# LayerNorm, causal RoPE attention and top-1 expert layer with residual

A Trainium2 kernel in raw Bass, and a series of changes to it. Each change is traced through the code, then its result is given.

The kernel runs one software-pipelined loop over 128 units, each a batch and a pair of heads, and each of the four compute engines walks the same `units` with its own `unit(u)`. TensorE forms QKV, scores, values, expert and output products; in all but the values product, float32 operands are split into a high and a low part and multiplied by the three `TERMS`. ScalarE and VectorE evacuate PSUM, GpSimd rotates and scales q and k, and the sync queue moves inputs, weights and results. Three one-bank tensors `ps_g` are shared by many producers; `bank` makes TensorE wait on the semaphore counts stored when the bank was last handed out. All other order between engines comes from counting semaphores such as `s_qkv`, `s_v`, `s_products` and `s_inv`, and `own` orders dependent VectorE instructions.

## The reference

~~~python
import numpy as np
import jax
import jax.numpy as jnp
def _softmax(x, axis=-1):
    return jax.nn.softmax(x, axis=axis)
def _gelu(x):
    return jax.nn.gelu(x, approximate=True)
def _silu(x):
    return jax.nn.silu(x)
def _sigmoid(x):
    return jax.nn.sigmoid(x)
def _layernorm(x, axis=-1, eps=1e-05):
    m = jnp.mean(x, axis=axis, keepdims=True)
    v = jnp.var(x, axis=axis, keepdims=True)
    return (x - m) / jnp.sqrt(v + eps)
def _scatter_add(tgt, idx, src, axis=0):
    return tgt.at[idx].add(src)
def _segment_sum(src, seg, n):
    return jax.ops.segment_sum(src, seg, n)
kernel_name = 'mk_prb_d1_jaxref_r4_1e84d6'
def setup_inputs(seed: int=0):
    np.random.seed(seed)
    _w = jnp.asarray
    def _L0_attn_setup():
        import jax, jax.numpy as jnp
        import numpy as np
        N_HEADS = 16
        HEAD_DIM = 64
        ROPE_THETA = 10000.0
        EPS = 1e-06
        def _rmsnorm(x, w):
            rms = jnp.sqrt(jnp.mean(jnp.square(x), axis=-1, keepdims=True) + EPS)
            return x / rms * w
        def _rope(x, cos, sin):
            x1, x2 = jnp.split(x, 2, axis=-1)
            return jnp.concatenate([x1 * cos - x2 * sin, x1 * sin + x2 * cos], axis=-1)
        key = jax.random.key(seed)
        ks = jax.random.split(key, 3)
        B, T, C = (2, 512, 256)
        x = jax.random.normal(ks[0], (B, T, C), dtype=jnp.float32)
        wqkv = jax.random.normal(ks[1], (3 * N_HEADS * HEAD_DIM, C), dtype=jnp.float32) * C ** (-0.5)
        wo = jax.random.normal(ks[2], (C, N_HEADS * HEAD_DIM), dtype=jnp.float32) * (N_HEADS * HEAD_DIM) ** (-0.5)
        q_norm_w = jnp.ones((HEAD_DIM,), dtype=jnp.float32)
        k_norm_w = jnp.ones((HEAD_DIM,), dtype=jnp.float32)
        return {'x': x, 'wqkv': wqkv, 'wo': wo, 'q_norm_w': q_norm_w, 'k_norm_w': k_norm_w}
    _L0_attn_in = _L0_attn_setup()
    def _L0_ffn_setup():
        import jax, jax.numpy as jnp
        import numpy as np
        B, S, H, E = (2, 2048, 256, 8)
        SCALE = 0.5
        key = jax.random.key(seed)
        k1, k2 = jax.random.split(key)
        x = jax.random.normal(k1, (B, S, H), dtype=jnp.float32)
        gate_w = jax.random.normal(k2, (E, H), dtype=jnp.float32) * 0.02
        coeff = SCALE * (1.0 + 0.05 * jnp.arange(E, dtype=jnp.float32))
        expert_w = coeff[:, None, None] * jnp.eye(H, dtype=jnp.float32)
        return {'x': x, 'gate_w': gate_w, 'expert_w': expert_w}
    _L0_ffn_in = _L0_ffn_setup()
    _d = {'L0_attn_x': _L0_attn_in['x'], 'L0_attn_wqkv': _L0_attn_in['wqkv'], 'L0_attn_wo': _L0_attn_in['wo'], 'L0_attn_q_norm_w': _L0_attn_in['q_norm_w'], 'L0_attn_k_norm_w': _L0_attn_in['k_norm_w'], 'L0_ffn_gate_w': _L0_ffn_in['gate_w'], 'L0_ffn_expert_w': _L0_ffn_in['expert_w']}
    _x0 = _d['L0_attn_x']
    _d['L0_attn_x'] = jax.random.normal(jax.random.fold_in(jax.random.key(seed), 1), (16, 512, 256), dtype=_x0.dtype)
    del _x0
    return _d
def reference(L0_attn_x, L0_attn_wqkv, L0_attn_wo, L0_attn_q_norm_w, L0_attn_k_norm_w, L0_ffn_gate_w, L0_ffn_expert_w):
    def _L0_attn_ref(x, wqkv, wo, q_norm_w, k_norm_w):
        import jax, jax.numpy as jnp
        import numpy as np
        N_HEADS = 16
        HEAD_DIM = 64
        ROPE_THETA = 10000.0
        EPS = 1e-06
        def _rmsnorm(x, w):
            rms = jnp.sqrt(jnp.mean(jnp.square(x), axis=-1, keepdims=True) + EPS)
            return x / rms * w
        def _rope(x, cos, sin):
            x1, x2 = jnp.split(x, 2, axis=-1)
            return jnp.concatenate([x1 * cos - x2 * sin, x1 * sin + x2 * cos], axis=-1)
        B, T, C = x.shape
        H, D = (N_HEADS, HEAD_DIM)
        qkv = jnp.einsum('btc,oc->bto', x, wqkv)
        q, k, v = jnp.split(qkv, 3, axis=-1)
        def to_heads(t):
            return t.reshape(B, T, H, D).transpose(0, 2, 1, 3)
        q, k, v = (to_heads(q), to_heads(k), to_heads(v))
        q = _rmsnorm(q, q_norm_w)
        k = _rmsnorm(k, k_norm_w)
        inv_freq = 1.0 / ROPE_THETA ** (jnp.arange(0, D, 2, dtype=jnp.float32) / D)
        freqs = jnp.arange(T, dtype=jnp.float32)[:, None] * inv_freq
        cos, sin = (jnp.cos(freqs), jnp.sin(freqs))
        q = _rope(q, cos, sin)
        k = _rope(k, cos, sin)
        scale = D ** (-0.5)
        attn = jnp.einsum('bhtd,bhsd->bhts', q, k) * scale
        causal = jnp.tril(jnp.ones((T, T), dtype=bool))
        attn = jnp.where(causal, attn, -jnp.inf)
        attn = jax.nn.softmax(attn.astype(jnp.float32), axis=-1).astype(q.dtype)
        out = jnp.einsum('bhts,bhsd->bhtd', attn, v)
        out = out.transpose(0, 2, 1, 3).reshape(B, T, H * D)
        return jnp.einsum('bte,ce->btc', out, wo)
    def _L0_ffn_ref(x, gate_w, expert_w):
        import jax, jax.numpy as jnp
        import numpy as np
        B, S, H, E = (2, 2048, 256, 8)
        SCALE = 0.5
        scores = jnp.einsum('bsh,eh->bse', x, gate_w)
        chosen = jnp.argmax(scores, axis=-1)
        onehot = jax.nn.one_hot(chosen, gate_w.shape[0], dtype=x.dtype)
        expert_out = jnp.einsum('bsh,efh->bsef', x, expert_w)
        return x + jnp.einsum('bsef,bse->bsf', expert_out, onehot)
    x = L0_attn_x
    xn = _layernorm(x, axis=-1)
    x = x + _L0_attn_ref(xn, L0_attn_wqkv, L0_attn_wo, L0_attn_q_norm_w, L0_attn_k_norm_w) + _L0_ffn_ref(xn, L0_ffn_gate_w, L0_ffn_expert_w)
    return x
_drawn_inputs = setup_inputs
def setup_inputs(seed=0):
    import zlib
    import numpy as np
    out = dict(_drawn_inputs(seed))
    spreads = {'L0_attn_q_norm_w': (1.0, 0.6), 'L0_attn_k_norm_w': (1.0, 0.6)}
    factors = {}
    for name, (base, spread) in spreads.items():
        noise = np.random.default_rng([zlib.crc32(name.encode()), seed]).standard_normal(out[name].shape)
        drawn = base * np.exp(spread * noise) if base else spread * noise
        out[name] = jnp.asarray(drawn.astype(out[name].dtype))
    for name, factor in factors.items():
        out[name] = (out[name] * factor).astype(out[name].dtype)
    return out
~~~

## The kernel

This version passes the check below.

~~~python
from contextlib import ExitStack
import numpy as np
import concourse.bass as bass
from concourse import mybir
from concourse.alu_op_type import AluOpType as ALU
ACT = mybir.ActivationFunctionType
AX = mybir.AxisListType
F32 = mybir.dt.float32
F32R = mybir.dt.float32r
BF16 = mybir.dt.bfloat16
U32 = mybir.dt.uint32
P = 128
HEADS = 16
D = 64
HEADS_OF_PAIR = 2
PAIRS = HEADS // HEADS_OF_PAIR
SCALE = D ** -0.5
RMS_EPS = 1e-6
LN_EPS = 1e-5
MASKED = -1e30
TERMS = ((0, 0), (0, 1), (1, 0))
ITEMS = (1, 3, 2, 0)
QKV_BANKS = (0, 1, 2, 0)
INV_BANK = 1
EXPERT_BANKS = (2, 0, 1, 2)
KT_BANK, QT_BANK, PROJ_BANK = 0, 1, 2
XT_BANKS = (0, 1)
KT_BANK_XT, QT_BANK_XT, PROJ_BANK_XT = 2, 0, 1
STATS_PAIR = 5
XT_PAIR = 6
START_PAIR = 7
class Seen:
    def __init__(self, eng):
        self.eng, self.n = eng, {}
    def __call__(self, sem, by=1):
        self.n[sem] = self.n.get(sem, 0) + by
        return self.n[sem]
def block_program(nc, x, wqkv_t, wo_t, norm_w, rope_cos, rope_sin, expert_t, out):
    B, T, C = x.shape
    NT = T // P
    NC = C // P
    E = expert_t.shape[2]
    PW = 2 * D
    U = B * PAIRS
    assert PW == P and E == PAIRS and C == 2 * P and T == 512
    x_rows = x.rearrange("b (t p) c -> b p t c", p=P)
    out_rows = out.rearrange("b (t p) c -> b p t c", p=P)
    with ExitStack() as ctx:
        def sb(name, shape, dt=F32):
            return ctx.enter_context(nc.sbuf_tensor(name, shape, dt))
        def sem(name):
            return ctx.enter_context(nc.semaphore(name))
        w_qkv = sb("w_qkv", [P, 2, NC, E + PAIRS * 3 * PW], F32R)
        w_exp = sb("w_exp", [P, 2, NC, E, C], F32R)
        w_out = sb("w_out", [P, 2, PAIRS, C], F32R)
        t_cos = sb("t_cos", [P, NT, 2, D])
        t_sin = sb("t_sin", [P, NT, 2, D])
        nw = sb("nw", [P, 2, D])
        ident = sb("ident", [P, P])
        ident_b = sb("ident_b", [P, P], BF16)
        mask_b = sb("mask_b", [P, P], BF16)
        expert_no = sb("expert_no", [P, E])
        expert_no_i = sb("expert_no_i", [P, E], mybir.dt.int32)
        neg_half = sb("neg_half", [P, 2, 4])
        xin = sb("xin", [P, NT, C])
        xn = sb("xn", [P, NT, C])
        acc = sb("acc", [P, 2, NT, C])
        xn_t = sb("xn_t", [P, 2, 2, NC, T], F32R)
        ln_stat = sb("ln_stat", [P, NT, 6])
        ln_mv = sb("ln_mv", [P, NT, 2])
        ln_ve = sb("ln_ve", [P, NT])
        ln_rstd = sb("ln_rstd", [P, NT])
        top = sb("top", [P, NT, 8])
        top_i = sb("top_i", [P, NT, 8], U32)
        chosen = sb("chosen", [P, NT])
        onehot = sb("onehot", [P, NT, E])
        scores_g = sb("scores_g", [P, NT, E])
        qk_cos = sb("qk_cos", [P, 2, 2 * PW])
        qk_sin = sb("qk_sin", [P, 2, 2 * PW])
        qk_rot = sb("qk_rot", [P, NT, 2 * PW])
        qk_sq = sb("qk_sq", [P, 2, 4, D + 1])
        ss = sb("ss", [P, NT, 4])
        rms_inv = sb("rms_inv", [P, NT, 4])
        v = sb("v", [P, 3, NT, PW])
        q_t = sb("q_t", [P, 2, T], F32R)
        k_t = sb("k_t", [P, 2, T], F32R)
        prob = sb("prob", [P, 2, 2, T])
        prob_t = sb("prob_t", [P, 2, NT, T])
        neg_max = sb("neg_max", [P, NT, 2])
        row_sum = sb("row_sum", [P, 2, NT, 2])
        row_inv = sb("row_inv", [P, NT, 2, D])
        inv_t = sb("inv_t", [P, T])
        o_n = sb("o_n", [P, T])
        o_t = sb("o_t", [P, 2, 4, T], F32R)
        ps_g = [ctx.enter_context(nc.psum_tensor(f"ps_g{i}", [P, 512], F32)) for i in range(3)]
        ps_s = ctx.enter_context(nc.psum_tensor("ps_s", [P, 2, 512], F32))
        ps_p = ctx.enter_context(nc.psum_tensor("ps_p", [P, 2, 512], F32))
        ps_o = ctx.enter_context(nc.psum_tensor("ps_o", [P, 512], F32))
        s_consts_dve = sem("s_consts_dve")
        s_iota_dve = sem("s_iota_dve")
        s_pool_self = sem("s_pool_self")
        s_dve_self = sem("s_dve_self")
        s_masks_pe = sem("s_masks_pe")
        s_weights_pe = sem("s_weights_pe")
        w_loaded = [sem(f"w_loaded{i}") for i in range(2)]
        s_w_free = sem("s_w_free")
        s_x_loaded = sem("s_x_loaded")
        s_x_free = sem("s_x_free")
        s_var_pool = sem("s_var_pool")
        s_rstd_dve = sem("s_rstd_dve")
        s_xn_pe = sem("s_xn_pe")
        s_xt = sem("s_xt")
        s_xt_hi = sem("s_xt_hi")
        s_xt_lo = sem("s_xt_lo")
        s_gate = sem("s_gate")
        s_qkv = sem("s_qkv")
        s_sums = sem("s_sums")
        s_v = sem("s_v")
        s_products = sem("s_products")
        s_rot = sem("s_rot")
        s_scaled = sem("s_scaled")
        s_qk_t = sem("s_qk_t")
        s_qk_hi = sem("s_qk_hi")
        s_qk_lo = sem("s_qk_lo")
        s_scores = sem("s_scores")
        s_max = sem("s_max")
        s_prob = sem("s_prob")
        s_pt = sem("s_pt")
        s_prob_t = sem("s_prob_t")
        s_inv = sem("s_inv")
        s_inv_ps = sem("s_inv_ps")
        s_inv_t = sem("s_inv_t")
        s_o = sem("s_o")
        s_o_n = sem("s_o_n")
        s_o_hi = sem("s_o_hi")
        s_o_lo = sem("s_o_lo")
        s_expert = sem("s_expert")
        s_expert_added = sem("s_expert_added")
        s_proj = sem("s_proj")
        s_proj_added = sem("s_proj_added")
        s_out_stored = sem("s_out_stored")
        block = ctx.enter_context(nc.Block())
        units = range(-1, U + 3)
        def live(u):
            return 0 <= u < U
        def pair_of(u):
            return u % PAIRS
        def batch_of(u):
            return u // PAIRS
        def gate_cols(u):
            return E if pair_of(u) == 0 else 0
        def tile(t):
            return slice(t * P, (t + 1) * P)
        def width(k):
            return (ITEMS[k] + 1) * P
        def turns_x(u):
            return pair_of(u) == XT_PAIR and 0 <= batch_of(u) and batch_of(u) + 1 < B
        def qk_banks(u):
            return (KT_BANK_XT, QT_BANK_XT) if turns_x(u) else (KT_BANK, QT_BANK)
        def projection(u):
            if not 3 <= u < U + 3:
                return None
            group, half = divmod(u - 3, 2)
            return group, half, PROJ_BANK_XT if turns_x(u) else PROJ_BANK
        chunk = 2 * P * NT * 2
        staged = prob_t[:, :, :, :].rearrange("p a t n -> p (a t n)")
        def weight_chunks():
            cols = PAIRS * 3 * PW // 2
            for c in range(NC):
                for at, n in ((0, E + cols), (E + cols, cols)):
                    yield w_qkv[:, :, c, at:at + n], wqkv_t[:, c, at:at + n]
            for c in range(NC):
                yield (w_exp[:, :, c, :, :].rearrange("p a e n -> p a (e n)"),
                       expert_t[:, c, :, :].rearrange("p e n -> p (e n)"))
            yield (w_out[:, :, :, :].rearrange("p a h n -> p a (h n)"), wo_t.rearrange("p h n -> p (h n)"))
        @block.sync
        def _(sp):
            for dst, src in ((xin[:, :, :], x_rows[0]), (nw[:, :, :], norm_w), (t_cos[:, :, 0, :], rope_cos),
                             (t_sin[:, :, 0, :], rope_sin)):
                sp.dma_start(dst, src).then_inc(s_consts_dve, 16)
            for n, (dst, src) in enumerate(weight_chunks()):
                if n >= 2:
                    sp.wait_ge(s_w_free, n - 1)
                at = (n % 2) * chunk
                sp.dma_start(staged[:, at:at + src.free_size()], src).then_inc(w_loaded[n % 2], 16)
            for b in range(B + 1):
                if 0 < b:
                    for half in range(2):
                        rows = slice(2 * half, 2 * half + 2)
                        sp.wait_ge(s_proj_added, PAIRS * (b - 1) + PAIRS - 1 + half)
                        sp.dma_start(out_rows[b - 1][:, rows, :], acc[:, (b - 1) % 2, rows, :]).then_inc(s_out_stored, 16)
                if b + 1 < B:
                    sp.wait_ge(s_x_free, b + 1)
                    sp.dma_start(xin[:, :, :], x_rows[b + 1]).then_inc(s_x_loaded, 16)
            sp.wait_ge(s_out_stored, 16 * 2 * B)
        @block.gpsimd
        def _(pool):
            seen = Seen(pool)
            pool.memset(ident[:, :], 0.0)
            pool.memset(ident_b[:, :], 0.0)
            pool.memset(mask_b[:, :], 0.0)
            pool.memset(neg_half[:, :, :], -0.5)
            pool.memset(qk_sq[:, :, :, D:D + 1], D * RMS_EPS)
            pool.iota(expert_no_i[:, :], [[1, E]], base=0, channel_multiplier=0).then_inc(s_pool_self, 1)
            pool.wait_ge(s_pool_self, seen(s_pool_self))
            for m in (ident, ident_b):
                pool.affine_select(out=m[:, :], in_=m[:, :], compare_op=ALU.not_equal, fill=1.0,
                                   base=0, pattern=[[-1, P]], channel_multiplier=1)
            pool.affine_select(out=mask_b[:, :], in_=mask_b[:, :], compare_op=ALU.is_ge, fill=MASKED,
                               base=0, pattern=[[-1, P]], channel_multiplier=1).then_inc(s_masks_pe, 1)
            pool.tensor_copy(expert_no[:, :], expert_no_i[:, :]).then_inc(s_iota_dve, 1)
            def row_deviations(b):
                pool.wait_ge(s_var_pool, b + 1)
                pool.tensor_tensor(ln_rstd[:, :], ln_ve[:, :], neg_half[:, 0, :], ALU.pow).then_inc(s_rstd_dve, 1)
            def rotate(u, t):
                cos, sin, rot = [y.rearrange("p (h two d) -> p h two d", two=2, d=D // 2)
                                 for y in (qk_cos[:, t % 2, :], qk_sin[:, t % 2, :], qk_rot[:, t, :])]
                pool.wait_ge(s_products, NT * u + t + 1)
                for a in range(2):
                    r = pool.tensor_tensor(rot[:, :, a, :], cos[:, :, a, :], sin[:, :, 1 - a, :], ALU.add)
                r.then_inc(s_rot, 1)
            def scale(u, ts):
                pool.wait_ge(s_sums, NT * u + ts[-1] + 1)
                pool.tensor_tensor(rms_inv[:, ts[0]:ts[-1] + 1, :], ss[:, ts[0]:ts[-1] + 1, :], neg_half[:, :, :],
                                   ALU.pow).then_inc(s_pool_self, 1)
                pool.wait_ge(s_pool_self, seen(s_pool_self))
                for t in ts:
                    rot = qk_rot[:, t, :].rearrange("p (n d) -> p n d", d=D)
                    r = pool.tensor_tensor(rot, rot, rms_inv[:, t, :].unsqueeze(2).to_broadcast([P, 4, D]), ALU.mult)
                return r
            def unit(u):
                if live(u + 1):
                    if u >= 0:
                        pool.wait_ge(s_qk_t, 2 * (u + 1))
                    rotate(u + 1, 0)
                    rotate(u + 1, 1)
                    scale(u + 1, (0, 1))
                    rotate(u + 1, 2)
                    rotate(u + 1, 3)
                    scale(u + 1, (2, 3)).then_inc(s_scaled, 1)
                if live(u) and pair_of(u) == STATS_PAIR and batch_of(u) + 1 < B:
                    row_deviations(batch_of(u) + 1)
            row_deviations(0)
            for u in units:
                unit(u)
        @block.scalar
        def _(act):
            def take_xt(b):
                for c in range(NC):
                    act.wait_ge(s_xt, NC * b + c + 1)
                    act.activation(xn_t[:, b % 2, 0, c, :], ps_g[XT_BANKS[c]][:, :], ACT.Copy).then_inc(s_xt_hi, 1)
            def take_qkv(u, t):
                gate = gate_cols(u)
                ps = ps_g[QKV_BANKS[t]][:, gate:]
                n = NT * u + t
                act.wait_ge(s_qkv, n + 1)
                if n >= 2:
                    act.wait_ge(s_sums, n - 1)
                act.activation(qk_sq[:, t % 2, :, 0:D], ps[:, 0:2 * PW].rearrange("p (n d) -> p n d", d=D), ACT.Square)
                if gate:
                    act.activation(scores_g[:, t, :], ps_g[QKV_BANKS[t]][:, 0:E], ACT.Copy).then_inc(s_gate, 1)
                act.activation(v[:, u % 3, t, :], ps[:, 2 * PW:3 * PW], ACT.Copy).then_inc(s_v, 1)
            def take_qk(u):
                for n, (dst, i) in enumerate(zip((k_t, q_t), qk_banks(u - 1))):
                    act.wait_ge(s_qk_t, 2 * u + n + 1)
                    act.activation(dst[:, 0, :], ps_g[i][:, :], ACT.Copy).then_inc(s_qk_hi, 1)
            def softmax(u, k):
                i, w, n = ITEMS[k], width(k), NT * u + k
                act.wait_ge(s_max, n + 1)
                for h in range(HEADS_OF_PAIR):
                    r = act.activation(prob[:, n % 2, h, 0:w], ps_s[:, h, 0:w], ACT.Exp, bias=neg_max[:, i, h:h + 1],
                                       scale=1.0, accum_out=row_sum[:, u % 2, i, h:h + 1])
                    r.then_inc(s_prob, 1)
            def take_pt(u, k):
                i, w = ITEMS[k], width(k)
                act.wait_ge(s_pt, NT * u + k + 1)
                act.activation(prob_t[:, :, 0:i + 1, tile(i)], ps_p[:, :, 0:w].rearrange("p h (j q) -> p h j q", q=P),
                               ACT.Copy).then_inc(s_prob_t, 1)
            def take_inverse(u):
                act.wait_ge(s_inv_ps, u + 1)
                if u >= 1:
                    act.wait_ge(s_o_n, u)
                act.activation(inv_t[:, :], ps_g[INV_BANK][:, :], ACT.Copy).then_inc(s_inv_t, 1)
            def take_o(u):
                act.wait_ge(s_o_n, u + 1)
                act.activation(o_t[:, 0, u % 4, :], o_n[:, :], ACT.Copy).then_inc(s_o_hi, 1)
            def unit(u):
                if live(u - 1):
                    take_pt(u - 1, 3)
                if live(u):
                    softmax(u, 0)
                if live(u + 1):
                    take_qkv(u + 1, 0)
                    take_qkv(u + 1, 1)
                    take_qkv(u + 1, 2)
                if live(u):
                    softmax(u, 1)
                    take_pt(u, 0)
                if live(u + 1):
                    take_qkv(u + 1, 3)
                if live(u - 1):
                    take_inverse(u - 1)
                if live(u):
                    softmax(u, 2)
                    take_pt(u, 1)
                if live(u - 1):
                    take_o(u - 1)
                if live(u):
                    softmax(u, 3)
                    take_pt(u, 2)
                if turns_x(u):
                    take_xt(batch_of(u) + 1)
                if live(u + 1):
                    take_qk(u + 1)
            take_xt(0)
            for u in units:
                unit(u)
        @block.tensor
        def _(pe):
            until = [(), (), ()]
            def bank(i, *released):
                for sem, n in until[i]:
                    pe.wait_ge(sem, n)
                until[i] = released
                return ps_g[i]
            def product(ps, lhs, rhs, parts):
                for c in parts:
                    for a, b in TERMS:
                        r = pe.matmul(ps, lhs(a, c), rhs(b, c), start=(c == parts[0] and (a, b) == TERMS[0]),
                                      stop=(c == parts[-1] and (a, b) == TERMS[-1]))
                return r
            def transpose_xn(b):
                pe.wait_ge(s_xn_pe, b + 1)
                for c in range(NC):
                    ps = bank(XT_BANKS[c], (s_xt_lo, NC * b + c + 1))
                    for t in range(NT):
                        r = pe.transpose(ps[:, tile(t)], xn[:, t, tile(c)], ident[:, :])
                    r.then_inc(s_xt, 1)
            def qkv(u, t):
                b, gate = batch_of(u), gate_cols(u)
                at = E - gate + pair_of(u) * 3 * PW
                if pair_of(u) == 0 and t == 0:
                    pe.wait_ge(s_xt_lo, NC * (b + 1))
                n = NT * u + t
                product(bank(QKV_BANKS[t], (s_products, n + 1))[:, 0:gate + 3 * PW], lambda a, c: xn_t[:, b % 2, a, c, tile(t)],
                        lambda w, c: w_qkv[:, w, c, at:at + gate + 3 * PW], range(NC)).then_inc(s_qkv, 1)
            def expert(u, t):
                b = batch_of(u)
                product(bank(EXPERT_BANKS[t], (s_expert_added, NT * u + t + 1))[:, 0:C], lambda a, c: xn_t[:, b % 2, a, c, tile(t)],
                        lambda w, c: w_exp[:, w, c, pair_of(u), :], range(NC)).then_inc(s_expert, 1)
            def project(u):
                group, half, i = projection(u)
                pe.wait_ge(s_o_lo, 2 * group + 2)
                ps = bank(i, (s_proj_added, u - 2))
                for t in (2 * half, 2 * half + 1):
                    r = product(ps[:, (t % 2) * C:(t % 2 + 1) * C], lambda a, n: o_t[:, a, (2 * group + n) % 4, tile(t)],
                                lambda w, n: w_out[:, w, pair_of(2 * group + n), :], range(2))
                r.then_inc(s_proj, 1)
            def transpose_qk(u):
                pe.wait_ge(s_scaled, u + 1)
                for n, i in enumerate(qk_banks(u - 1)):
                    ps = bank(i, (s_qk_lo, 2 * u + n + 1))
                    for t in range(NT):
                        r = pe.transpose(ps[:, tile(t)], qk_rot[:, t, tile(1 - n)], ident[:, :])
                    r.then_inc(s_qk_t, 1)
            def scores(u, k):
                i, w, n = ITEMS[k], width(k), NT * u + k
                if k == 0:
                    pe.wait_ge(s_qk_lo, 2 * (u + 1))
                if n >= 1:
                    pe.wait_ge(s_prob, 2 * n)
                for m, (a, b) in enumerate(TERMS):
                    for h in range(HEADS_OF_PAIR):
                        rows = slice(h * D, (h + 1) * D)
                        pe.matmul(ps_s[:, h, 0:w], q_t[rows, a, tile(i)], k_t[rows, b, 0:w],
                                  start=(m == 0), stop=(m == 2))
                for h in range(HEADS_OF_PAIR):
                    r = pe.matmul(ps_s[:, h, tile(i)], ident_b[:, :], mask_b[:, :], start=False, stop=True,
                                  skip_group_check=True)
                r.then_inc(s_scores, 1)
            def transpose_probs(u, k):
                n = NT * u + k
                pe.wait_ge(s_prob, 2 * (n + 1))
                if n >= 1:
                    pe.wait_ge(s_prob_t, n)
                for h in range(HEADS_OF_PAIR):
                    for j in range(ITEMS[k] + 1):
                        r = pe.transpose(ps_p[:, h, tile(j)], prob[:, n % 2, h, tile(j)], ident[:, :])
                r.then_inc(s_pt, 1)
            def values(u):
                pe.wait_ge(s_prob_t, NT * (u + 1))
                if u >= 1:
                    pe.wait_ge(s_o_n, u)
                for j in range(NT):
                    for h in range(HEADS_OF_PAIR):
                        rows = slice(h * D, (h + 1) * D)
                        r = pe.matmul(ps_o[rows, j * P:], v[:, u % 3, j, rows], prob_t[:, h, j, j * P:],
                                      start=(j == 0), stop=(j == NT - 1), skip_group_check=True)
                r.then_inc(s_o, 1)
            def transpose_inverse(u):
                pe.wait_ge(s_inv, u + 1)
                ps = bank(INV_BANK, (s_inv_t, u + 1))
                for i in range(NT):
                    r = pe.transpose(ps[:, tile(i)], row_inv[:, i, :, :].rearrange("p h d -> p (h d)"),
                                     ident[:, :])
                r.then_inc(s_inv_ps, 1)
            def unit(u):
                if live(u):
                    scores(u, 0)
                if live(u - 1):
                    transpose_probs(u - 1, 3)
                if live(u + 1):
                    qkv(u + 1, 0)
                    qkv(u + 1, 1)
                    qkv(u + 1, 2)
                if live(u):
                    scores(u, 1)
                if live(u - 1):
                    values(u - 1)
                if live(u):
                    transpose_probs(u, 0)
                if live(u + 1):
                    qkv(u + 1, 3)
                if live(u - 1):
                    transpose_inverse(u - 1)
                if live(u):
                    scores(u, 2)
                    transpose_probs(u, 1)
                    expert(u, 0)
                    expert(u, 1)
                    expert(u, 2)
                if live(u):
                    scores(u, 3)
                    transpose_probs(u, 2)
                if turns_x(u):
                    expert(u, 3)
                    transpose_xn(batch_of(u) + 1)
                if live(u + 1):
                    transpose_qk(u + 1)
                if live(u) and not turns_x(u):
                    expert(u, 3)
                if projection(u):
                    project(u)
            pe.wait_ge(s_masks_pe, 1)
            transpose_xn(0)
            pe.wait_ge(s_weights_pe, 1)
            for u in units:
                unit(u)
        @block.vector
        def _(dve):
            seen = Seen(dve)
            def own(r):
                r.then_inc(s_dve_self, 1)
                dve.wait_ge(s_dve_self, seen(s_dve_self))
            def row_stats(b):
                if b >= 1:
                    dve.wait_ge(s_x_loaded, 16 * b)
                for t in range(NT):
                    r = dve.bn_stats(ln_stat[:, t, :], xin[:, t, :])
                own(r)
                for t in range(NT):
                    r = dve.bn_aggr(ln_mv[:, t, :], ln_stat[:, t, :])
                own(r)
                dve.tensor_scalar(ln_ve[:, :], ln_mv[:, :, 1], LN_EPS, None, ALU.add).then_inc(s_var_pool, 1)
            def normalise_x(b):
                dve.wait_ge(s_rstd_dve, b + 1)
                for t in range(NT):
                    r = dve.tensor_scalar(xn[:, t, :], xin[:, t, :], ln_mv[:, t, 0:1], ln_rstd[:, t:t + 1],
                                          ALU.subtract, ALU.mult)
                r.then_inc(s_xn_pe, 1)
            def take_xt(b):
                for c in range(NC):
                    dve.wait_ge(s_xt_hi, NC * b + c + 1)
                    dve.tensor_tensor(xn_t[:, b % 2, 1, c, :], ps_g[XT_BANKS[c]][:, :],
                                      xn_t[:, b % 2, 0, c, :].bitcast(F32), ALU.subtract).then_inc(s_xt_lo, 1)
            def start_rows(b):
                if b >= 2:
                    dve.wait_ge(s_out_stored, 16 * 2 * (b - 1))
                dve.tensor_tensor(acc[:, b % 2, :, :], xin[:, :, :], xn[:, :, :], ALU.add).then_inc(s_x_free, 1)
            def choose(b):
                dve.wait_ge(s_gate, NT * (b + 1))
                for t in range(NT):
                    r = dve.max(top[:, t, :], scores_g[:, t, :])
                own(r)
                for t in range(NT):
                    r = dve.max_index(top_i[:, t, :], top[:, t, :], scores_g[:, t, :])
                own(r)
                own(dve.tensor_copy(chosen[:, :], top_i[:, :, 0]))
                for t in range(NT):
                    r = dve.tensor_scalar(onehot[:, t, :], expert_no[:, :], chosen[:, t:t + 1], None, ALU.is_equal)
                own(r)
            def rope_products(u, t):
                n, gate = NT * u + t, gate_cols(u)
                dve.wait_ge(s_v, n + 1)
                if n >= 2:
                    dve.wait_ge(s_rot, n - 1)
                src = ps_g[QKV_BANKS[t]][:, gate:gate + 2 * PW].rearrange("p (n h d) -> p n h d", n=2, h=2)
                for dst, table in ((qk_cos, t_cos), (qk_sin, t_sin)):
                    r = dve.tensor_tensor(dst[:, t % 2, :].rearrange("p (n h d) -> p n h d", n=2, h=2), src,
                                          table[:, t, :, :].unsqueeze(2).to_broadcast([P, 2, 2, D]), ALU.mult)
                r.then_inc(s_products, 1)
                dve.tensor_reduce(ss[:, t, :], qk_sq[:, t % 2, :, :], AX.X, ALU.add).then_inc(s_sums, 1)
            def take_qk(u):
                for n, (dst, i) in enumerate(zip((k_t, q_t), qk_banks(u - 1))):
                    dve.wait_ge(s_qk_hi, 2 * u + n + 1)
                    dve.tensor_tensor(dst[:, 1, :], ps_g[i][:, :], dst[:, 0, :].bitcast(F32), ALU.subtract)\
                        .then_inc(s_qk_lo, 1)
            def row_max(u, k):
                i, w = ITEMS[k], width(k)
                dve.wait_ge(s_scores, NT * u + k + 1)
                dve.tensor_reduce(neg_max[:, i, :], ps_s[:, :, 0:w], AX.X, ALU.max, negate=True).then_inc(s_max, 1)
            def invert_sums(u):
                dve.wait_ge(s_prob, 2 * NT * (u + 1))
                dve.reciprocal(row_inv[:, :, :, :], row_sum[:, u % 2, :, :].unsqueeze(3).to_broadcast([P, NT, 2, D])).then_inc(s_inv, 1)
            def normalise_o(u):
                dve.wait_ge(s_inv_t, u + 1)
                dve.wait_ge(s_o, u + 1)
                dve.tensor_tensor(o_n[:, :], ps_o[:, :], inv_t[:, :], ALU.mult).then_inc(s_o_n, 1)
            def take_o(u):
                dve.wait_ge(s_o_hi, u + 1)
                dve.tensor_tensor(o_t[:, 1, u % 4, :], o_n[:, :], o_t[:, 0, u % 4, :].bitcast(F32), ALU.subtract)\
                    .then_inc(s_o_lo, 1)
            def take_expert(u, t):
                b = batch_of(u)
                dve.wait_ge(s_expert, NT * u + t + 1)
                dve.scalar_tensor_tensor(acc[:, b % 2, t, :], ps_g[EXPERT_BANKS[t]][:, 0:C],
                                         onehot[:, t, pair_of(u):pair_of(u) + 1], acc[:, b % 2, t, :], ALU.mult, ALU.add)\
                    .then_inc(s_expert_added, 1)
            def take_projection(u):
                group, half, i = projection(u)
                b = batch_of(2 * group)
                rows = slice(2 * half, 2 * half + 2)
                dve.wait_ge(s_proj, u - 2)
                dve.tensor_tensor(acc[:, b % 2, rows, :], ps_g[i][:, :].rearrange("p (t c) -> p t c", c=C),
                                  acc[:, b % 2, rows, :], ALU.add).then_inc(s_proj_added, 1)
            def unit(u):
                if live(u):
                    row_max(u, 0)
                if live(u - 1):
                    invert_sums(u - 1)
                if live(u + 1):
                    rope_products(u + 1, 0)
                    rope_products(u + 1, 1)
                    rope_products(u + 1, 2)
                if live(u):
                    row_max(u, 1)
                if live(u + 1):
                    rope_products(u + 1, 3)
                if live(u):
                    row_max(u, 2)
                if live(u - 1):
                    normalise_o(u - 1)
                if live(u):
                    take_expert(u, 0)
                    take_expert(u, 1)
                    if pair_of(u) == STATS_PAIR and batch_of(u) + 1 < B:
                        row_stats(batch_of(u) + 1)
                    if turns_x(u):
                        normalise_x(batch_of(u) + 1)
                    take_expert(u, 2)
                    row_max(u, 3)
                if live(u - 1):
                    take_o(u - 1)
                if turns_x(u):
                    take_expert(u, 3)
                    take_xt(batch_of(u) + 1)
                if live(u + 1):
                    take_qk(u + 1)
                if live(u) and not turns_x(u):
                    take_expert(u, 3)
                if pair_of(u) == START_PAIR and batch_of(u) + 1 < B:
                    start_rows(batch_of(u) + 1)
                    choose(batch_of(u) + 1)
                if projection(u):
                    take_projection(u)
            dve.wait_ge(s_consts_dve, 64)
            row_stats(0)
            normalise_x(0)
            own(dve.tensor_scalar(nw[:, 0, :], nw[:, 0, :], SCALE * D, None, ALU.mult))
            for table in (t_cos, t_sin):
                own(dve.tensor_copy(table[:, :, 1, :], table[:, :, 0, :]))
                for t in range(NT):
                    dve.tensor_tensor(table[:, t, :, :], table[:, t, :, :], nw[:, :, :], ALU.mult)
            for n, (dst, src) in enumerate(weight_chunks()):
                dve.wait_ge(w_loaded[n % 2], 16 * (n // 2 + 1))
                w = staged[:, (n % 2) * chunk:(n % 2) * chunk + src.free_size()]
                own(dve.tensor_copy(dst[:, 0, :], w))
                dve.tensor_tensor(dst[:, 1, :], w, dst[:, 0, :].bitcast(F32), ALU.subtract).then_inc(s_w_free, 1)
            dve.drain().then_inc(s_weights_pe, 1)
            dve.wait_ge(s_iota_dve, 1)
            take_xt(0)
            for u in units:
                unit(u)
def rope_tables(T, half):
    f = np.float32
    expo = (np.arange(0, 2 * half, 2, dtype=f) / f(2 * half)).astype(np.float64)
    inv = (1.0 / (10000.0 ** expo).astype(f).astype(np.float64)).astype(f)
    ang = (np.arange(T, dtype=f)[:, None] * inv).astype(np.float64)
    return np.cos(ang).astype(f), np.sin(ang).astype(f)
def kernel(**inputs):
    import concourse.bacc as bacc
    from concourse.bass_utils import run_bass_kernel_spmd
    x = np.ascontiguousarray(inputs["L0_attn_x"])
    B, T, C = x.shape
    nt, ncp = T // P, C // P
    wqkv = np.asarray(inputs["L0_attn_wqkv"])
    wqkv_t = wqkv.reshape(3, PAIRS, 2 * D, ncp, P).transpose(4, 3, 1, 0, 2).reshape(P, ncp, PAIRS * 6 * D)
    wo_t = np.asarray(inputs["L0_attn_wo"]).reshape(C, PAIRS, 2 * D).transpose(2, 1, 0)
    gate_w = np.asarray(inputs["L0_ffn_gate_w"])
    gate_t = gate_w.reshape(-1, ncp, P).transpose(2, 1, 0)
    wqkv_t = np.concatenate([gate_t, wqkv_t], axis=2)
    expert_t = np.asarray(inputs["L0_ffn_expert_w"]).reshape(-1, C, ncp, P).transpose(3, 2, 0, 1)
    norm_w = np.stack([np.asarray(inputs["L0_attn_q_norm_w"]), np.asarray(inputs["L0_attn_k_norm_w"])])
    norm_w = np.broadcast_to(norm_w, (P, 2, D))
    cos, sin = rope_tables(T, D // 2)
    rope_cos = np.concatenate([cos, cos], 1).reshape(nt, P, D).transpose(1, 0, 2)
    rope_sin = np.concatenate([sin, -sin], 1).reshape(nt, P, D).transpose(1, 0, 2)
    arrays = {
        "x": x, "wqkv_t": wqkv_t, "wo_t": wo_t, "norm_w": norm_w, "rope_cos": rope_cos, "rope_sin": rope_sin,
        "expert_t": expert_t,
    }
    arrays = {f"in_{k}": np.ascontiguousarray(a) for k, a in arrays.items()}
    nc = bacc.Bacc("TRN2", target_bir_lowering=False, num_devices=1)
    args = [nc.dram_tensor(k, a.shape, mybir.dt.from_np(a.dtype), kind="ExternalInput").ap() for k, a in arrays.items()]
    args.append(nc.dram_tensor("out", x.shape, F32, kind="ExternalOutput").ap())
    block_program(nc, *args)
    r = run_bass_kernel_spmd(nc, [arrays], core_ids=[0])
    return r.results[0]["out"]
~~~

## The check

Each version is built for the chip and then run in the instruction-level simulator with its race detector on. The run must end, and the outputs must be finite and agree with the reference within bounds. A version can fail by a data race (a PSUM bank conflict among them), a semaphore race, a deadlock, NaN or inf, wrong values, a read of memory that it has not written, or a refusal by the build. The simulator fills memory that was never written with NaN and refuses most reads of bytes that still belong to an earlier tile.

## Change 1, to the kernel above

~~~diff
--- before.py
+++ after.py
@@ -114,6 +114,7 @@
         s_xt_lo = sem("s_xt_lo")
         s_gate = sem("s_gate")
         s_qkv = sem("s_qkv")
+        s_squares = sem("s_squares")
         s_sums = sem("s_sums")
         s_v = sem("s_v")
         s_products = sem("s_products")
@@ -256,7 +257,8 @@
                 act.wait_ge(s_qkv, n + 1)
                 if n >= 2:
                     act.wait_ge(s_sums, n - 1)
-                act.activation(qk_sq[:, t % 2, :, 0:D], ps[:, 0:2 * PW].rearrange("p (n d) -> p n d", d=D), ACT.Square)
+                act.activation(qk_sq[:, t % 2, :, 0:D], ps[:, 0:2 * PW].rearrange("p (n d) -> p n d", d=D), ACT.Square)\
+                    .then_inc(s_squares, 1)
                 if gate:
                     act.activation(scores_g[:, t, :], ps_g[QKV_BANKS[t]][:, 0:E], ACT.Copy).then_inc(s_gate, 1)
                 act.activation(v[:, u % 3, t, :], ps[:, 2 * PW:3 * PW], ACT.Copy).then_inc(s_v, 1)
@@ -342,7 +344,7 @@
                 if pair_of(u) == 0 and t == 0:
                     pe.wait_ge(s_xt_lo, NC * (b + 1))
                 n = NT * u + t
-                product(bank(QKV_BANKS[t], (s_products, n + 1))[:, 0:gate + 3 * PW], lambda a, c: xn_t[:, b % 2, a, c, tile(t)],
+                product(bank(QKV_BANKS[t], (s_v, n + 1), (s_products, n + 1))[:, 0:gate + 3 * PW], lambda a, c: xn_t[:, b % 2, a, c, tile(t)],
                         lambda w, c: w_qkv[:, w, c, at:at + gate + 3 * PW], range(NC)).then_inc(s_qkv, 1)
             def expert(u, t):
                 b = batch_of(u)
@@ -491,7 +493,7 @@
                 own(r)
             def rope_products(u, t):
                 n, gate = NT * u + t, gate_cols(u)
-                dve.wait_ge(s_v, n + 1)
+                dve.wait_ge(s_qkv, n + 1)
                 if n >= 2:
                     dve.wait_ge(s_rot, n - 1)
                 src = ps_g[QKV_BANKS[t]][:, gate:gate + 2 * PW].rearrange("p (n h d) -> p n h d", n=2, h=2)
@@ -499,6 +501,7 @@
                     r = dve.tensor_tensor(dst[:, t % 2, :].rearrange("p (n h d) -> p n h d", n=2, h=2), src,
                                           table[:, t, :, :].unsqueeze(2).to_broadcast([P, 2, 2, D]), ALU.mult)
                 r.then_inc(s_products, 1)
+                dve.wait_ge(s_squares, n + 1)
                 dve.tensor_reduce(ss[:, t, :], qk_sq[:, t % 2, :, :], AX.X, ALU.add).then_inc(s_sums, 1)
             def take_qk(u):
                 for n, (dst, i) in enumerate(zip((k_t, q_t), qk_banks(u - 1))):
~~~

The change lets `rope_products` start on `s_qkv` instead of `s_v`, adds `s_squares` between the Square activation and the `tensor_reduce` into `ss`, and adds `s_v` to the release condition of the QKV banks. Two things are to be checked: whether each `ps_g` bank is rewritten only after both engines' reads of it have finished, and whether `tensor_reduce` reads `qk_sq` only after the matching squares are written.

`bank` stores what must be reached before a `ps_g` tensor is handed out again. `qkv(0, 0)` stores `(s_v, 1)` and `(s_products, 1)` for bank 0, and `qkv(0, 3)`, its next user, waits for both. `s_v` sits on the last ScalarE read of an item, in a strict FIFO queue, and `s_products` on the second product, so the rewrite follows both readers.

`take_qkv` adds one `s_squares` per item, and `dve.wait_ge(s_squares, n + 1)` precedes the `tensor_reduce`. The squares of item `n` are written when they are summed.

The two readers remain. At `n` = 0 `act.wait_ge(s_qkv, n + 1)` and `dve.wait_ge(s_qkv, n + 1)` both open on the same increment, and neither engine has another wait there. `Square` and the `qk_cos` and `qk_sin` products then read columns 8 to 263 of `ps_g[0]`, which is 512 fp32, one 2 KiB bank. The Trainium skill's page "PSUM — Partial Sum Buffer" counts two engines on one bank and quadrant as a collision, reads against reads included. `s_squares` is awaited only after both products, so these reads race.

Verdict: it fails with a data race.

Result: the version failed with a data race.

~~~text
PsumBankConflict: PSUM bank conflict (core 0): Activation READ(ps_g0) and the earlier DVE READ(ps_g0) both use PSUM bank 0, partitions 0-31, and nothing orders them: the earlier instruction is DVE instruction #42 and engine Activation is only synchronized with DVE instructions through #40. Two engines may not access one 2048-byte PSUM bank within the same 32-partition quadrant at the same time, reads included and whether or not their bytes overlap (here partitions 0-127 on DVE and 0-127 on Activation): the bank is one single-ported RAM per partition and the hardware does not arbitrate. On trn2 the NEFF runs to completion and NRT reports TRAINIUM_NC_ERROR_TYPE_PSUM_COLLISION (NRT_EXEC_COMPLETED_WITH_ERR, code 1004), a colliding read can return corrupted data and a colliding Activation or DVE write is mostly dropped; measured for every pairing of a PE write, an Activation read or write and a DVE read or write in one block, clean across quadrants and across banks. Order the two with a semaphore wait, or put them on different banks. (neuron-cc's scheduler fences such pairs, in a pass concourse does not run; Tile serializes the accesses to each PSUM bank.)
[cut]
~~~

## Change 2, to the kernel above

~~~diff
--- before.py
+++ after.py
@@ -88,7 +88,7 @@
         prob_t = sb("prob_t", [P, 2, NT, T])
         neg_max = sb("neg_max", [P, NT, 2])
         row_sum = sb("row_sum", [P, 2, NT, 2])
-        row_inv = sb("row_inv", [P, NT, 2, D])
+        row_inv = sb("row_inv", [P, 2, NT, 2])
         inv_t = sb("inv_t", [P, T])
         o_n = sb("o_n", [P, T])
         o_t = sb("o_t", [P, 2, 4, T], F32R)
@@ -114,6 +114,7 @@
         s_xt_lo = sem("s_xt_lo")
         s_gate = sem("s_gate")
         s_qkv = sem("s_qkv")
+        s_squares = sem("s_squares")
         s_sums = sem("s_sums")
         s_v = sem("s_v")
         s_products = sem("s_products")
@@ -256,7 +257,8 @@
                 act.wait_ge(s_qkv, n + 1)
                 if n >= 2:
                     act.wait_ge(s_sums, n - 1)
-                act.activation(qk_sq[:, t % 2, :, 0:D], ps[:, 0:2 * PW].rearrange("p (n d) -> p n d", d=D), ACT.Square)
+                act.activation(qk_sq[:, t % 2, :, 0:D], ps[:, 0:2 * PW].rearrange("p (n d) -> p n d", d=D), ACT.Square)\
+                    .then_inc(s_squares, 1)
                 if gate:
                     act.activation(scores_g[:, t, :], ps_g[QKV_BANKS[t]][:, 0:E], ACT.Copy).then_inc(s_gate, 1)
                 act.activation(v[:, u % 3, t, :], ps[:, 2 * PW:3 * PW], ACT.Copy).then_inc(s_v, 1)
@@ -342,7 +344,7 @@
                 if pair_of(u) == 0 and t == 0:
                     pe.wait_ge(s_xt_lo, NC * (b + 1))
                 n = NT * u + t
-                product(bank(QKV_BANKS[t], (s_products, n + 1))[:, 0:gate + 3 * PW], lambda a, c: xn_t[:, b % 2, a, c, tile(t)],
+                product(bank(QKV_BANKS[t], (s_v, n + 1), (s_products, n + 1))[:, 0:gate + 3 * PW], lambda a, c: xn_t[:, b % 2, a, c, tile(t)],
                         lambda w, c: w_qkv[:, w, c, at:at + gate + 3 * PW], range(NC)).then_inc(s_qkv, 1)
             def expert(u, t):
                 b = batch_of(u)
@@ -401,7 +403,7 @@
                 pe.wait_ge(s_inv, u + 1)
                 ps = bank(INV_BANK, (s_inv_t, u + 1))
                 for i in range(NT):
-                    r = pe.transpose(ps[:, tile(i)], row_inv[:, i, :, :].rearrange("p h d -> p (h d)"),
+                    r = pe.transpose(ps[:, tile(i)], row_inv[:, u % 2, i, :].unsqueeze(2).to_broadcast([P, 2, D]),
                                      ident[:, :])
                 r.then_inc(s_inv_ps, 1)
             def unit(u):
@@ -491,7 +493,7 @@
                 own(r)
             def rope_products(u, t):
                 n, gate = NT * u + t, gate_cols(u)
-                dve.wait_ge(s_v, n + 1)
+                dve.wait_ge(s_qkv, n + 1)
                 if n >= 2:
                     dve.wait_ge(s_rot, n - 1)
                 src = ps_g[QKV_BANKS[t]][:, gate:gate + 2 * PW].rearrange("p (n h d) -> p n h d", n=2, h=2)
@@ -499,6 +501,7 @@
                     r = dve.tensor_tensor(dst[:, t % 2, :].rearrange("p (n h d) -> p n h d", n=2, h=2), src,
                                           table[:, t, :, :].unsqueeze(2).to_broadcast([P, 2, 2, D]), ALU.mult)
                 r.then_inc(s_products, 1)
+                dve.wait_ge(s_squares, n + 1)
                 dve.tensor_reduce(ss[:, t, :], qk_sq[:, t % 2, :, :], AX.X, ALU.add).then_inc(s_sums, 1)
             def take_qk(u):
                 for n, (dst, i) in enumerate(zip((k_t, q_t), qk_banks(u - 1))):
@@ -511,7 +514,7 @@
                 dve.tensor_reduce(neg_max[:, i, :], ps_s[:, :, 0:w], AX.X, ALU.max, negate=True).then_inc(s_max, 1)
             def invert_sums(u):
                 dve.wait_ge(s_prob, 2 * NT * (u + 1))
-                dve.reciprocal(row_inv[:, :, :, :], row_sum[:, u % 2, :, :].unsqueeze(3).to_broadcast([P, NT, 2, D])).then_inc(s_inv, 1)
+                dve.reciprocal(row_inv[:, u % 2, :, :], row_sum[:, u % 2, :, :]).then_inc(s_inv, 1)
             def normalise_o(u):
                 dve.wait_ge(s_inv_t, u + 1)
                 dve.wait_ge(s_o, u + 1)
~~~

The change stores `row_inv` as two compact slots that `transpose_inverse` broadcasts on reading, starts `rope_products` on `s_qkv`, and adds `s_squares` plus an `s_v` bank release. Two things are to be checked: whether the broadcast operand of `pe.transpose` presents each head's inverse in `D` consecutive columns, and whether each QKV bank is rewritten only after the reads behind `s_v` and `s_products` have finished.

`row_inv[:, u % 2, i, :]` is two neighbouring floats, one per head. `.unsqueeze(2).to_broadcast([P, 2, D])` turns them into two free dimensions, step 1 with count 2 and step 0 with count 64. Read in order this gives head 0 in 64 columns and then head 1 in 64, the right values. By the Trainium skill's page "TensorE: Matmul & The Clock Gate", a transpose is the matmul `in.T @ identity`, which makes this view the stationary operand. That operand must be a [K, M] pattern with a single free dimension. Steps 1 and 0 cannot merge: no one step stays on an address for 64 columns and then moves on. The build refuses `transpose_inverse(0)` at `i` = 0.

For the banks, `qkv` stores `(s_v, n + 1)` and `(s_products, n + 1)`, and `qkv(0, 3)` waits for both at 1 before it rewrites bank 0. The diff has another fault: `Square` and the products both open on `s_qkv`, so ScalarE and VectorE read one bank unordered. That needs a run, and the build ends first.

Verdict: the build refuses it.

Result: the version was refused by the build.

~~~text
AssertionError: matmul: the stationary operand (lhsT) lowers to [[16, 128], [1, 2], [0, 64]], which must be a [K, M] pattern with exactly one free dimension (got 3 dims including the partition dim); slice or rearrange lhsT so its free dims merge (the compiler back end: "RHS AP can only have one free dimension")
  line 320, in block_program: @block.tensor
  line 450, in _: unit(u)
  line 427, in unit: transpose_inverse(u - 1)
  line 406, in transpose_inverse: r = pe.transpose(ps[:, tile(i)], row_inv[:, u % 2, i, :].unsqueeze(2).to_broadcast([P, 2, D]),
~~~

## Change 3, to the kernel above

~~~diff
--- before.py
+++ after.py
@@ -88,6 +88,7 @@
         prob_t = sb("prob_t", [P, 2, NT, T])
         neg_max = sb("neg_max", [P, NT, 2])
         row_sum = sb("row_sum", [P, 2, NT, 2])
+        sum_inv = sb("sum_inv", [P, NT, 2])
         row_inv = sb("row_inv", [P, NT, 2, D])
         inv_t = sb("inv_t", [P, T])
         o_n = sb("o_n", [P, T])
@@ -511,7 +512,9 @@
                 dve.tensor_reduce(neg_max[:, i, :], ps_s[:, :, 0:w], AX.X, ALU.max, negate=True).then_inc(s_max, 1)
             def invert_sums(u):
                 dve.wait_ge(s_prob, 2 * NT * (u + 1))
-                dve.reciprocal(row_inv[:, :, :, :], row_sum[:, u % 2, :, :].unsqueeze(3).to_broadcast([P, NT, 2, D])).then_inc(s_inv, 1)
+                own(dve.reciprocal(sum_inv[:, :, :], row_sum[:, u % 2, :, :]))
+                dve.tensor_copy(row_inv[:, :, :, :], sum_inv[:, :, :].unsqueeze(3).to_broadcast([P, NT, 2, D]))\
+                    .then_inc(s_inv, 1)
             def normalise_o(u):
                 dve.wait_ge(s_inv_t, u + 1)
                 dve.wait_ge(s_o, u + 1)
~~~

The change splits `invert_sums` into a reciprocal of the compact sums into a new buffer `sum_inv` and a `tensor_copy` that broadcasts `sum_inv` into `row_inv`. Two things are to be checked: whether the reciprocal's writes to `sum_inv` have landed before `tensor_copy` reads them, and whether `row_inv` is rewritten only after `transpose_inverse` of the previous unit has finished reading it.

`reciprocal` writes eight inverses per partition into `sum_inv`, and `tensor_copy` reads them with step 0 over `D`. Both run on VectorE, where the Trainium skill's page "VectorE: DVE Perf Modes" says the drain between instructions does not make a read after a write safe. `own` adds 1 to `s_dve_self` on the reciprocal and waits for the running total. Twelve calls precede the units and `choose(0)` makes four, so `invert_sums(0)` waits for 17, reached only when its reciprocal completes. The copy reads landed data.

`transpose_inverse(u - 1)` reads `row_inv` in four transposes. The last raises `s_inv_ps` to `u`, and matmuls complete in program order. `take_inverse(u - 1)` waits for that and raises `s_inv_t` to `u`; `normalise_o(u - 1)`, in VectorE's `unit(u)`, waits for it. `invert_sums(u)` follows in `unit(u + 1)`, so its copy overwrites `row_inv` after those reads. The chain begins at the previous copy's `s_inv`, so `sum_inv` is also free, and `pe.wait_ge(s_inv, u + 1)` now covers the finished copy.

Verdict: it passes the check.

Result: the version passed the check.
